# A change to a kernel

A Trainium2 kernel in raw Bass. Each change is traced through the code before it is run; then its result is given, and at the end why.

## The inputs

The reference program's inputs, by name, type and shape:

~~~text
x: float32 [32, 128, 512]
ctx_512: float32 [32, 128, 128]
g_xattn: float32 [1]
g_ffn: float32 [1]
L0_ffn_Wg1: float32 [8, 512]
L0_ffn_Wg2: float32 [8, 8]
L0_ffn_Wup: float32 [8, 256, 512]
L0_ffn_bup: float32 [8, 256]
L0_ffn_Wdown: float32 [8, 512, 256]
L0_ffn_bdown: float32 [8, 512]
~~~

## The kernel

This version passes the check below. Parts that the changes do not touch are left out, as marked.

~~~python
import concourse.bass as bass
from concourse import mybir
from contextlib import ExitStack
F32 = mybir.dt.float32
F32R = mybir.dt.float32r
BF16 = mybir.dt.bfloat16
I32 = mybir.dt.int32
U32 = mybir.dt.uint32
ALU = mybir.AluOpType
ACT = mybir.ActivationFunctionType
X_AXIS = mybir.AxisListType.X
P = 128
B, S, D = 32, 128, 512
KV, G, HD = 8, 4, 16
H = KV * G
E, HE = 8, 256
DC, HC = D // P, HE // P
# ... lines 18 to 24 stand in the diff
GROUPS = STAGES * E
KNOWN = 5
SURE = (KNOWN + 1) * E
PAIR = 2 * E
PAD = 64
REGION = B * S + P
ROWS = E * REGION
TILES = 2 * B + E - 1
EARLY = 2 * SEG[0] - (E - 1)
MIDDLE = 2 * SEG[KNOWN - 1]
PARTS = ((0, MIDDLE), (MIDDLE, TILES))
# ... lines 36 to 44 left out
O_LOAD, O_NORM, O_S, O_ST, O_OUT, O_GATE, O_ROUTE, O_SLOT = range(8)
# ... lines 46 to 50 left out
RING = 4
LOADS = 4
def valid(b, n=B):
    return not isinstance(b, int) or 0 <= b < n
def wait(eng, sem, value):
    if not isinstance(value, int) or value > 0:
        eng.wait_ge(sem, value)
# ... lines 58 to 62 left out
def level_of(m):
    return next(n for n in SEG if m < n)
# ... lines 65 to 75 left out
def block_kernel(nc, x_d, ctx_d, gx_d, gf_d, wg1_d, wg2_d, w_d, bup_d, bdn_d, out_d):
# ... lines 77 to 80 left out
    with top:
        def sb(name, shape, dt, stack=top):
            return stack.enter_context(nc.sbuf_tensor(name, shape, dt))
        def sem(name):
            return top.enter_context(nc.semaphore(name))
        slot_all = sb("slot_all", [P, 2 * B], F32)
        gap_all = sb("gap_all", [P, B], F32)
        filled = sb("filled", [P, (B + 1) * E], F32)
# ... lines 89 to 91 left out
        ident_f = sb("ident_f", [P, P], F32)
        tile_no = sb("tile_no", [P, 1], F32)
        e_no = sb("e_no", [P, E], F32)
# ... lines 95 to 116 left out
        v_aug = [sb(f"v_aug{i}", [P, KV * 32], F32, p1) for i in range(RING)]
        probs = sb("probs", [P, KV * G * S], F32, p1)
        o_sb = sb("o_sb", [P, G * S], F32, p1)
        nm_parts = sb("nm_parts", [P, D], BF16, p1)
# ... lines 121 to 123 left out
        tooth = sb("tooth", [P, PAIRS], F32, p1)
        parity = sb("parity", [P, 2], F32, p1)
        pick = [sb(f"pick{i}", [P, P], BF16, p1) for i in range(2)]
        ident_b = sb("ident_b", [P, P], BF16, p1)
        before = sb("before", [P, P], BF16, p1)
        ones_b = sb("ones_b", [P, P], BF16, p1)
# ... lines 130 to 157 left out
        cap = sb("cap", [P, GROUPS], F32, p1)
# ... lines 159 to 176 left out
        from_slot = sb("from_slot", [P, LEVELS * PAIR], F32, pt)
        back = sb("back", [P, LEVELS * PAIR], F32, pt)
        back_by = sb("back_by", [P, LEVELS * PAIR], F32, pt)
        shift = sb("shift", [P, 2 * B], F32, pt)
        newest = [sb(f"newest{i}", [P, PAD + GROUPS], F32, pt) for i in range(2)]
        cells = sb("cells", [P, (LEVELS - 1) * 2 * GAP * PAIR], F32, pt)
        pt.close()
        r_in += [sb(f"r_in{i}", [P, D], F32, p2) for i in range(1, RRING)]
        y1 = [sb(f"y1_{i}", [P, D], F32, p2) for i in range(YRING)]
        y2 = [sb(f"y2_{i}", [P, D], F32, p2) for i in range(YRING)]
        p2.close()
        p12.close()
        s_ps = top.enter_context(nc.psum_tensor("s_ps", [P, 2 * HALF], F32))
        st_ps = top.enter_context(nc.psum_tensor("st_ps", [P, 2 * HALF], F32))
        bank_q, bank_a, bank_b, bank_c = (top.enter_context(nc.psum_tensor(f"bank_{n}", [P, 512], F32)) for n in "qabc")
        bank = [s_ps[:, 0:512], s_ps[:, 512:1024], st_ps[:, 0:512], st_ps[:, 512:1024],
# ... lines 193 to 199 stand in the diff
        w_loaded = sem("w_loaded")
        w_hi_done, w_lo_done = sem("w_hi_done"), sem("w_lo_done")
        n_stats, n_mv, n_ve, n_rs, n_done = (sem(f"n_{n}") for n in ("stats", "mv", "ve", "rs", "done"))
        v_done, parity_done, pick_done = sem("v_done"), sem("parity_done"), sem("pick_done")
        qt_done, kt_done, qt_copied, kt_copied = sem("qt_done"), sem("kt_done"), sem("qt_copied"), sem("kt_copied")
        s_done, max_done = sem("s_done"), sem("max_done")
        nm_hi, nm_lo, nmt_done, nmt_copied = sem("nm_hi"), sem("nm_lo"), sem("nmt_done"), sem("nmt_copied")
        st_done = [sem(f"st_done{i}") for i in range(2)]
        exp_done = [sem(f"exp_done{i}") for i in range(2)]
        pv_done, o_copied, on_done = sem("pv_done"), sem("o_copied"), sem("on_done")
        rden_done, att_done, res_done = (sem(n) for n in ("rden_done", "att_done", "res_done"))
        res_stored = [sem(f"res_stored{i}") for i in range(2)]
        o_stats, o_mv, o_ve, o_rs, z_done = (sem(n) for n in ("o_stats", "o_mv", "o_ve", "o_rs", "z_done"))
        zt_done, zt_copied, lg1_done, th_done, lg2_done, lg_copied = (
            sem(n) for n in ("zt_done", "zt_copied", "lg1_done", "th_done", "lg2_done", "lg_copied"))
        top_done, idx_done, idxf_done, masks_done, m12_done, gap_done = (
            sem(n) for n in ("top_done", "idx_done", "idxf_done", "masks_done", "m12_done", "gap_done"))
        rank_done, pos_done, run_done, slot_done, sloti_done, slotall_done = (
            sem(n) for n in ("rank_done", "pos_done", "run_done", "slot_done", "sloti_done", "slotall_done"))
        scattered = [sem(f"scattered{i}") for i in range(RING)]
        bup_loaded, bdn_loaded, late_half, late_done = (
            sem(n) for n in ("bup_loaded", "bdn_loaded", "late_half", "late_done"))
        tab_step, zero_done, ends_done, pads_done, exp2_done, coef_step, rows_done = (
            sem(n) for n in ("tab_step", "zero_done", "ends_done", "pads_done", "exp2_done", "coef_step", "rows_done"))
        tab_in = [sem(f"tab_in{i}") for i in range(2)]
        tile_loaded = [sem(f"tile_loaded{i}") for i in range(RING)]
        ft_done, zh_done, zl_done, up_done, u_done, tanh_done, h_done = (
            sem(n) for n in ("ft_done", "zh_done", "zl_done", "up_done", "u_done", "tanh_done", "h_done"))
        ht_done, hh_done, hl_done, dn_done, y_done = (sem(n) for n in ("ht_done", "hh_done", "hl_done", "dn_done", "y_done"))
        y_stored = [sem(f"y_stored{i}") for i in range(2)]
        held = [sem(f"held{i}") for i in range(1)]
        y1_loaded = [sem(f"y1_loaded{i}") for i in range(YRING)]
        y2_loaded = [sem(f"y2_loaded{i}") for i in range(YRING)]
        r_loaded = [sem(f"r_loaded{i}") for i in range(RRING)]
        mix1, scaled, mix2 = sem("mix1"), sem("scaled"), sem("mix2")
        stored = [sem(f"stored{i}") for i in range(RRING)]
# ... lines 236 to 246 left out
        def _(sp):
            def first_tiles():
                for b in range(SEG[0] - RING, SEG[0]):
# ... lines 250 to 254 left out
            def step(s, u):
                if s == SOLO:
                    sp.wait_ge(pv_done, 2 * B)
                    sp.wait_ge(on_done, 2 * B)
                    sp.dma_start(bdn[:, :], bdn_d.to_broadcast([P, E * D])).then_inc(bdn_loaded, 16)
# ... lines 260 to 266 left out
                b, p = s - O_OUT, (u - O_OUT) % 2
# ... lines 268 to 279 left out
                if s == SOLO - 2:
# ... lines 281 to 285 left out
                    sp.dma_start(bup[:, :], bup_d.to_broadcast([P, E * HE])).then_inc(bup_loaded, 16)
# ... lines 287 to 303 left out
            for s in range(TSTEPS):
# ... lines 305 to 313 left out
                if valid(t, TILES):
                    sp.wait_ge(y_done, t + 1)
                    sp.dma_start(y_d[t * P:(t + 1) * P, :], y_sb[p][:, :]).then_inc(y_stored[p], 16)
                if s == 6:
                    scattered_all(sp)
                    sp.wait_ge(pads_done, 16 * E)
                    load_tile(EARLY)
                if 6 <= s < 6 + RING - 1:
# ... lines 322 to 328 stand in the diff
                            sp.wait_ge(res_stored[b % 2], ring2(b, b % 2))
                    load_residual(s - 20)
                for m in mixed_at(s - 3):
                    store_mixed(m)
                for m in mixed_at(s - 6):
                    if m + RRING < B:
                        load_residual(m + RRING)
            for q in range(RRING):
                sp.wait_ge(stored[q], 16 * len(range(q, B, RRING)))
        @block.gpsimd
        def _(pool):
            g = nc.gpsimd
            def hold(i, n):
# ... lines 342 to 379 stand in the diff
                ins.then_inc(tab_step, 1)
            def then(ins):
                step_of(ins)
                pool.wait_ge(tab_step, link[0])
            def tiles_up(caps, counts):
                then(g.tensor_scalar(caps, counts, 1.0 / P, 0.5 - 0.5 / P, ALU.mult, ALU.add))
                then(g.tensor_scalar(caps, caps, UP, None, ALU.add))
                then(g.tensor_scalar(caps, caps, -UP, None, ALU.add))
            def count_tiles(lo, hi):
                if lo == 0:
                    then(g.tensor_tensor(cap[:, 0:E], filled[:, SEG[0] * E:(SEG[0] + 1) * E], filled[:, 0:E],
                                         ALU.subtract))
# ... lines 392 to 400 stand in the diff
                        by_stage(cap, at, hi),
                        filled[:, first:first + (hi - at) * GAP * E].rearrange("p (j n) -> p j n", j=hi - at)[:, :, 0:E],
                        bases(hi - at), ALU.subtract))
            def add_up(t, n, down):
                while n > down:
                    n //= 2
                    then(g.tensor_tensor(t[..., 0:n], t[..., 0:n], t[..., n:2 * n], ALU.add))
            def sum_step(i, far, n):
                then(g.tensor_tensor(scan[1 - i][:, PAD:PAD + n], scan[i][:, PAD:PAD + n],
                                     scan[i][:, PAD - far:PAD + n - far], ALU.add))
            def highest_yet(a, b, pad, n, far):
                while far < n:
                    here, there = a[:, pad:pad + n], b[:, pad:pad + n]
                    then(g.tensor_tensor(there, a[:, pad - far:pad + n - far], here, ALU.subtract))
                    then(g.tensor_scalar(there, there, 0.0, None, ALU.max))
                    then(g.tensor_tensor(there, there, here, ALU.add))
                    a, b, far = b, a, 2 * far
                return a[:, pad:pad + n]
            def table(i, n):
                size = (SURE, GROUPS)[i]
                full = 1 << (size - 2).bit_length()
                lo, hi = PARTS[i]
                stages = size // E
                tend = scan[1][:, PAD:PAD + size]
                if n == 0:
                    count_tiles(*((0, KNOWN + 1), (KNOWN + 1, STAGES))[i])
                if n == 1:
                    at = cap[:, (0, SURE)[i]:size]
                    then(g.tensor_scalar(at, at, 1.0 / P, 0.5 - 0.5 / P, ALU.mult, ALU.add))
                    then(g.tensor_scalar(at, at, UP, None, ALU.add))
                    then(g.tensor_scalar(at, at, -UP, None, ALU.add))
                if n == 2:
# ... lines 433 to 435 left out
                    step_of(g.tensor_copy(scan[0][:, PAD:PAD + E], cap[:, 0:E]))
                    then(g.tensor_tensor(scan[0][:, PAD + E:PAD + size], cap[:, E:size], cap[:, 0:size - E],
                                         ALU.subtract))
# ... lines 439 to 444 left out
                if n == 5:
                    then(g.tensor_tensor(row0[:, 0:size], cap[:, 0:size], tend, ALU.subtract))
                    then(g.tensor_scalar(row0[:, 0:size], row0[:, 0:size], float(P), None, ALU.mult))
                    then(g.tensor_tensor(by_stage(row0, 0, stages), by_stage(row0, 0, stages), bases(stages), ALU.add))
                if n == 6:
                    then(g.tensor_tensor(drop[:, 0:size - 1], row0[:, 1:size], row0[:, 0:size - 1], ALU.subtract))
                    then(g.memset(over[:, size - 1:full], 0.0))
                    then(g.tensor_scalar(over[:, 0:size - 1], tend[:, 0:size - 1], tile_no[:, 0:1], None, ALU.is_le))
                if n == 7:
                    then(g.tensor_tensor(over[:, 0:size - 1], over[:, 0:size - 1], drop[:, 0:size - 1], ALU.mult))
                    add_up(over, full, 8)
                if n == 8:
                    add_up(over, 8, 1)
                    then(g.tensor_scalar(tile_row[:, :], tile_no[:, :], float(P), row0[:, 0:1], ALU.mult, ALU.add))
                    then(g.tensor_tensor(tile_row[:, :], tile_row[:, :], over[:, 0:1], ALU.add))
                    if i == 1:
                        then(g.tensor_scalar(tile_sum[:, :], tile_no[:, :], tend[:, GROUPS - 1:GROUPS], None,
                                             ALU.is_lt))
                        then(g.tensor_tensor(tile_row[:, :], tile_row[:, :], tile_sum[:, :], ALU.mult))
                if n == 9:
                    then(g.tensor_copy(col_r[:, :], tile_row[:, :]))
                    g.dma_start(tab_r[0:1, lo:hi], col_r[lo:hi, :]).then_inc(tab_in[i], 16)
                    then(g.tensor_scalar(over[:, 0:E], filled[:, 0:E], tile_row[:, 0:1], None, ALU.is_le))
                if n == 10:
                    add_up(over, E, 1)
                    then(g.tensor_scalar(over[:, 0:1], over[:, 0:1], -1.0, None, ALU.add))
                    then(g.tensor_copy(col_e[:, :], over[:, 0:1]))
                    g.dma_start(tab_e[0:1, lo:hi], col_e[lo:hi, :]).then_inc(tab_in[i], 16)
            def by_stage(t, lo=0, hi=STAGES):
                return t[:, lo * E:hi * E].rearrange("p (j e) -> p j e", e=E)
            def bases(n):
                return filled[:, 0:E].unsqueeze(1).to_broadcast([P, n, E])
            def newest_tiles():
# ... lines 478 to 481 left out
                step_of(g.tensor_copy(first[:, 0:E], cap[:, 0:E]))
                then(g.tensor_tensor(first[:, E:GROUPS], cap[:, E:GROUPS], cap[:, 0:GROUPS - E], ALU.subtract))
                then(g.tensor_scalar(first, first, 0.0, None, ALU.is_gt))
                then(g.tensor_tensor(first, first, tend, ALU.mult))
                then(g.tensor_tensor(low[:, :], cap[:, :], highest_yet(newest[0], newest[1], PAD, GROUPS, E),
                                     ALU.subtract))
                then(g.tensor_scalar(low[:, :], low[:, :], float(P), None, ALU.mult))
                then(g.tensor_tensor(by_stage(low), by_stage(low), bases(STAGES), ALU.add))
            def pairs_of(t):
                return t[:, :].rearrange("p (j e c) -> p j e c", e=E, c=2)
            def ways_back():
                step_of(g.tensor_copy(pairs_of(from_slot)[:, :, :, 0], bases(LEVELS)))
                then(g.tensor_scalar(pairs_of(from_slot)[:, :, :, 1], by_stage(cap, 0, LEVELS), float(P), None, ALU.mult))
                step_of(g.tensor_copy(pairs_of(back)[:, :, :, 0], by_stage(low, 0, LEVELS)))
                step_of(g.tensor_copy(pairs_of(back)[:, :, :, 1], by_stage(row0, 1)))
                then(g.tensor_tensor(pairs_of(from_slot)[:, :, :, 1], pairs_of(from_slot)[:, :, :, 1], bases(LEVELS),
                                     ALU.add))
                then(g.tensor_tensor(back_by[:, 1:LEVELS * PAIR], back[:, 1:LEVELS * PAIR],
                                     back[:, 0:LEVELS * PAIR - 1], ALU.subtract))
                then(g.tensor_copy(back_by[:, :].rearrange("p (j c) -> p j c", c=PAIR)[:, :, 0],
                                   back[:, :].rearrange("p (j c) -> p j c", c=PAIR)[:, :, 0]))
            def rows_of(lo, hi):
                first, last = (SEG[lo - 1] if lo else 0), SEG[hi - 1]
                nj, each = hi - lo, 2 * (last - first) // (hi - lo)
                cols = slice(2 * first, 2 * last)
                c = cells[:, 0:nj * each * PAIR].rearrange("p (j n c) -> p j n c", j=nj, c=PAIR)
                def per_level(t):
                    return (t[:, lo * PAIR:hi * PAIR].rearrange("p (j c) -> p j c", c=PAIR).unsqueeze(2)
                            .to_broadcast([P, nj, each, PAIR]))
                then(g.tensor_tensor(
                    c, slot_all[:, cols].rearrange("p (j n) -> p j n", j=nj).unsqueeze(3).to_broadcast(
                        [P, nj, each, PAIR]), per_level(from_slot), ALU.subtract))
                then(g.tensor_scalar(c, c, 0.0, None, ALU.is_ge))
                then(g.tensor_tensor(c, c, per_level(back_by), ALU.mult))
                add_up(c, PAIR, 1)
                then(g.tensor_tensor(shift[:, cols].rearrange("p (j n) -> p j n", j=nj),
                                     slot_all[:, cols].rearrange("p (j n) -> p j n", j=nj), c[:, :, :, 0],
                                     ALU.subtract))
                g.tensor_copy(rows_all[:, cols], shift[:, cols]).then_inc(rows_done, 1)
            def step(s, u):
                b0 = s - O_LOAD
                b1 = s - O_NORM
                b5, p5_, q5 = s - O_GATE, (u - O_GATE) % 2, (u - O_GATE) % RING
                b7, q7 = s - O_SLOT, (u - O_SLOT) % RING
                if valid(b1):
                    pool.wait_ge(w_hi_done, b1 + 1)
                    g.tensor_tensor(w_lo[:, bass.ds(b1 * WCHUNK, WCHUNK)], wst[:, :],
                                    w_hi[:, bass.ds(b1 * WCHUNK, WCHUNK)].bitcast(F32),
                                    ALU.subtract).then_inc(w_lo_done, 1)
                if valid(b5):
                    pool.wait_ge(res_loaded[p5_], ring2(b5, p5_))
                    pool.wait_ge(att_done, 2 * b5 + 2)
                    g.tensor_tensor(x_res[p5_][:, :], x_res[p5_][:, :], z[q5][:, :], ALU.add).then_inc(res_done, 1)
                    if TAB0 <= s < TAB0 + 11:
                        if s == TAB0:
                            pool.wait_ge(run_done, SEG[KNOWN - 1])
                        table(0, s - TAB0)
                    pool.wait_ge(o_mv, b5 + 1)
                    g.tensor_tensor(ve_o[:, :], mv_o[:, 1:2], eps[:, :], ALU.add).then_inc(o_ve, 1)
# ... lines 541 to 544 left out
                    hold(0, b7)
                    for j in range(2):
                        g.indirect_dma_start(
                            out=slots_d, out_offset=bass.IndirectOffsetOnAxis(ap=slot_i[q7][:, j:j + 1], axis=0),
                            in_=z[q7][:, :], in_offset=None).then_inc(scattered[q7], 16)
                if valid(b0):
                    pool.wait_ge(n_mv, b0 + 1)
                    wait(pool, n_done, b0)
# ... lines 553 to 558 stand in the diff
                    g.memset(r_in[0][:, :], 0.0).then_inc(zero_done, 1)
            pipeline(step, STEPS, RING)
            pool.wait_ge(run_done, B)
            for n in range(11):
                table(1, n)
            pool.wait_ge(slotall_done, B)
            scattered_all(pool)
            for b in range(B - 2, B):
                pool.wait_ge(res_stored[b % 2], ring2(b, b % 2))
# ... lines 568 to 574 stand in the diff
            def gather(m, n):
                for j, (y, done, read) in enumerate(((y2, y2_loaded, mix1), (y1, y1_loaded, mix2))):
                    if m - YRING < LATE:
                        wait(pool, read, m - YRING + 1)
                    else:
                        pool.wait_ge(late_done, m - YRING - LATE + 1)
                    g.indirect_dma_start(out=y[m % YRING][:, :], out_offset=None,
                                         in_=y_d[0:tiles_through(n) * P, :],
                                         in_offset=bass.IndirectOffsetOnAxis(
                                             ap=rows_all[:, 2 * m + 1 - j:2 * m + 2 - j], axis=0)
                                         ).then_inc(done[m % YRING], 16)
            for s in range(TSTEPS):
                for m in mixed_at(s - 2):
                    if m >= LATE:
                        continue
                    pool.wait_ge(r_loaded[m % RRING], 16 * (m // RRING + 1))
                    pool.wait_ge(mix1, m + 1)
                    g.tensor_tensor(r_in[m % RRING][:, :], r_in[m % RRING][:, :], y1[m % YRING][:, :],
# ... lines 593 to 599 stand in the diff
        @block.scalar
        def _(act):
            a = nc.scalar
            act.dma_start(gates_raw[:, 0:1], gx_d.rearrange("(a n) -> a n", a=1).to_broadcast([P, 1])).then_inc(const_dma, 16)
            act.dma_start(gates_raw[:, 1:2], gf_d.rearrange("(a n) -> a n", a=1).to_broadcast([P, 1])).then_inc(const_dma, 16)
# ... lines 605 to 613 stand in the diff
                a.activation(th_sb[:, :], bank_c[0:E, 0:S], ACT.Tanh).then_inc(th_done, 1)
            def gate_rows(b):
                act.wait_ge(zt_done, b + 1)
                wait(act, lg1_done, b)
                a.activation(z_t[:, :], bank_c[:, :], ACT.Copy).then_inc(zt_copied, 1)
            def step(s, u):
                b1, p1_, r1 = s - O_NORM, (u - O_NORM) % 2, (u - O_NORM) % RING
                b3, p3_ = s - O_ST, (u - O_ST) % 2
                b4 = s - O_OUT
                b5 = s - O_GATE
                b6 = s - O_ROUTE
                def exps(b, half, i):
# ... lines 626 to 629 left out
                    a.activation(out, st_ps[:, :].rearrange("t (k n) -> t k n", k=2), ACT.Exp,
                                 scale=HD ** -0.5).then_inc(exp_done[half], 1)
# ... lines 632 to 646 left out
                if valid(b1):
                    act.wait_ge(c_loaded[p1_], ring2(b1, p1_))
                    wait(act, pv_done, 2 * (b1 - 3))
                    a.activation(v_aug[r1][:, :].rearrange("p (k c) -> p k c", c=32)[:, :, 0:HD],
                                 c_in[p1_][:, :].rearrange("p (k d) -> p k d", d=HD), ACT.Copy,
                                 scale=gates[:, 0:1]).then_inc(v_done, 1)
                if valid(b3):
                    exps(b3, 0, 0)
                if valid(b1):
                    act.wait_ge(kt_done, b1 + 1)
                    wait(act, st_done[1], 2 * (b1 - 4) + 2)
                    for i in range(2):
                        a.activation(k_t[r1][:, i * P:(i + 1) * P], bank_c[:, 0:P], ACT.Copy,
                                     scale=parity[:, i:i + 1]).then_inc(kt_copied, 1)
                    act.wait_ge(qt_done, b1 + 1)
                    a.activation(q_t[r1][:, :], bank_q[:, :], ACT.Copy).then_inc(qt_copied, 1)
                if valid(b4):
                    o_out(b4, 1)
                if valid(b3):
                    exps(b3, 0, 1)
                if valid(b5):
                    gate_rows(b5)
# ... lines 669 to 724 left out
            hidden(0)
            tile_tanh(1)
            gate_tanh(B - 1)
            for s in range(4, TSTEPS):
                tile_step(s)
                if s == 6:
                    act.wait_ge(gap_done, B)
                    a.activation(egap[:, :], gap_all[:, :], ACT.Exp).then_inc(exp2_done, 1)
# ... lines 733 to 746 stand in the diff
                v.reciprocal(rden[:, :].rearrange("p (g k) -> p g k", g=G), o[:, :, :, HD]).then_inc(rden_done, 1)
            def attend(b, q, grp):
                o = bank_b[:, :].rearrange("p (g k c) -> p g k c", g=G, c=32)
                dve.wait_ge(rden_done, 2 * b + grp + 1)
                if grp == 0:
                    wait(dve, scattered[q], ring4(b - RING, q, 32))
                v.tensor_tensor(
                    z[q][:, :].rearrange("p (k g d) -> p g k d", g=G, d=HD)[:, :, 4 * grp:4 * grp + 4, :],
                    o[:, :, :, 0:HD],
                    rden[:, :].rearrange("p (g k) -> p g k", g=G).unsqueeze(3).to_broadcast([P, G, 4, HD]),
                    ALU.mult).then_inc(att_done, 1)
            link = [0]
            def then(ins):
                link[0] += 1
                ins.then_inc(coef_step, 1)
                dve.wait_ge(coef_step, link[0])
            def weights_of_choices(n):
                if n == 0:
                    dve.wait_ge(exp2_done, 1)
                    then(v.tensor_scalar(coef[0][:, :], egap[:, :], 1.0, None, ALU.add))
                if n == 1:
                    then(v.reciprocal(coef[0][:, :], coef[0][:, :]))
                if n == 2:
                    dve.wait_ge(gate_ready, 1)
                    then(v.tensor_scalar(coef[0][:, :], coef[0][:, :], gates[:, 1:2], None, ALU.mult))
                if n == 3:
                    v.tensor_tensor(coef[1][:, :], coef[0][:, :], egap[:, :], ALU.mult).then_inc(coef_step, 1)
            def both_masks(b, p):
                dve.wait_ge(masks_done, 2 * b + 2)
                v.tensor_tensor(m12[p][:, :], m1[p][:, :], m2[p][:, :], ALU.add).then_inc(m12_done, 1)
            def place(b):
                dve.wait_ge(rank_done, b + 1)
                wait(dve, run_done, b)
                v.tensor_tensor(pos[:, :], bank_b[:, 0:E], filled[:, bass.ds(b * E, E)], ALU.add).then_inc(pos_done, 1)
                v.tensor_tensor(filled[:, bass.ds(b * E + E, E)], filled[:, bass.ds(b * E, E)],
                                bank_b[:, E:2 * E], ALU.add).then_inc(run_done, 1)
            def slots(b, p):
                dve.wait_ge(pos_done, b + 1)
                v.tensor_tensor_reduce(out=junk[:, 0:E], in0=m1[p][:, :], in1=pos[:, :], scale=1.0,
                                       scalar=0.0, op0=ALU.mult, op1=ALU.add,
                                       accum_out=slot_f[:, 0:1]).then_inc(slot_done, 1)
                v.tensor_tensor_reduce(out=junk[:, E:2 * E], in0=m2[p][:, :], in1=pos[:, :], scale=1.0,
                                       scalar=0.0, op0=ALU.mult, op1=ALU.add,
# ... lines 790 to 799 left out
            def choices(b, p):
                dve.wait_ge(top_done, b + 1)
                v.tensor_tensor(gap_all[:, bass.ds(b, 1)], top8[:, 1:2], top8[:, 0:1],
                                ALU.subtract).then_inc(gap_done, 1)
# ... lines 804 to 807 left out
            def masks(b, p):
                dve.wait_ge(idxf_done, b + 1)
                v.tensor_scalar(m1[p][:, :], e_no[:, :], idxf[:, 0:1], None,
                                ALU.is_equal).then_inc(masks_done, 1)
                v.tensor_scalar(m2[p][:, :], e_no[:, :], idxf[:, 1:2], None,
                                ALU.is_equal).then_inc(masks_done, 1)
            def step(s, u):
                b0, p0_ = s - O_LOAD, (u - O_LOAD) % 2
                b1, p1_ = s - O_NORM, (u - O_NORM) % 2
                b2, p2_ = s - O_S, (u - O_S) % 2
                b3, p3_ = s - O_ST, (u - O_ST) % 2
                b4, q4 = s - O_OUT, (u - O_OUT) % RING
# ... lines 820 to 822 left out
                def maxima(j):
# ... lines 824 to 827 left out
                    v.tensor_reduce(out, s_ps[:, :].rearrange("s (r g c t) -> s r g c t", r=2, g=2, c=2),
                                    X_AXIS, ALU.max, negate=True).then_inc(max_done, 1)
                if valid(b3):
                    hi, lo = (nm_parts[:, :].rearrange("s (n c) -> s n c", c=HD)[:, :, j:j + 1] for j in range(2))
# ... lines 832 to 834 left out
                    v.tensor_copy(hi, src).then_inc(nm_hi, 1)
                    dve.wait_ge(nm_hi, b3 + 1)
                    v.tensor_tensor(lo, src, hi, ALU.subtract).then_inc(nm_lo, 1)
# ... lines 838 to 847 left out
                if valid(b1):
                    dve.wait_ge(n_rs, b1 + 1)
                    wait(dve, qt_done, b1)
                    v.tensor_scalar(q_perm[:, :].rearrange("s (g k d) -> s k g d", g=G, d=HD),
                                    x_in[p1_][:, :].rearrange("s (k g d) -> s k g d", g=G, d=HD),
                                    mv_n[:, 0:1], rs_n[:, :], ALU.subtract, ALU.mult).then_inc(n_done, 1)
# ... lines 854 to 870 left out
                if valid(b5):
                    dve.wait_ge(o_rs, b5 + 1)
                    v.tensor_scalar(z[q5][:, :], x_res[p5_][:, :], mv_o[:, 0:1], rs_o[:, :], ALU.subtract,
                                    ALU.mult).then_inc(z_done, 1)
# ... lines 875 to 884 left out
                if valid(b2):
                    maxima(3)
                if valid(b0):
                    dve.wait_ge(x_loaded[p0_], ring2(b0, p0_))
                    v.bn_stats(st_n[:, :], x_in[p0_][:, :]).then_inc(n_stats, 1)
                if valid(b0):
                    dve.wait_ge(n_stats, b0 + 1)
                if valid(b6):
# ... lines 893 to 898 stand in the diff
            expert = {}
            def experts(t):
                if valid(t, TILES) and t not in expert:
                    dve.wait_ge(tab_in[0 if t < MIDDLE else 1], 32)
                    last = min(t + LOADS, MIDDLE if t < MIDDLE else TILES)
                    _, found = nc.values_load_multi_w_load_instructions(
                        tab_e[0:1, t:last], engines=[mybir.EngineType.DVE], min_val=0, max_val=E - 1,
                        skip_runtime_bounds_check_because="an entry counts the true ones of E comparisons, less one")
                    expert.update(zip(range(t, last), found))
            def hidden_rest(t):
# ... lines 909 to 911 left out
                v.tensor_tensor(hl[p][:, :], bank[4 + p][:, 0:HE], hh[p][:, :].bitcast(F32),
                                ALU.subtract).then_inc(hl_done, 1)
            def rows_rest(t):
# ... lines 915 to 917 left out
                v.tensor_tensor(zl[p][:, :], bank[p][:, :], zh[p][:, :].bitcast(F32),
                                ALU.subtract).then_inc(zl_done, 1)
            def biased(t):
# ... lines 921 to 925 left out
                v.tensor_tensor(u_sb[p][:, :], bank[2 + p][:, 0:HE], bup[:, bass.ds(expert[t] * HE, HE)],
                                ALU.add).then_inc(u_done, 1)
            def out_rows(t):
# ... lines 929 to 933 left out
                v.scalar_tensor_tensor(y_sb[p][:, :], bank[4 + p][:, :], 0.5, bdn[:, bass.ds(expert[t] * D, D)],
                                       ALU.mult, ALU.add).then_inc(y_done, 1)
            def gated(t):
# ... lines 937 to 939 left out
                v.scalar_tensor_tensor(t_sb[p][:, :], t_sb[p][:, :], 1.0, u_sb[p][:, :], ALU.add,
                                       ALU.mult).then_inc(h_done, 1)
            def mixed_late(m):
# ... lines 943 to 945 left out
                v.scalar_tensor_tensor(r_in[r][:, :], y2[y][:, :], coef[1][:, m:m + 1], r_in[r][:, :],
                                       ALU.mult, ALU.add).then_inc(late_half, 1)
                dve.wait_ge(late_half, i + 1)
                dve.wait_ge(y1_loaded[y], 16 * (m // YRING + 1))
                v.scalar_tensor_tensor(r_in[r][:, :], y1[y][:, :], coef[0][:, m:m + 1], r_in[r][:, :],
                                       ALU.mult, ALU.add).then_inc(late_done, 1)
            def tile_step(s):
# ... lines 953 to 965 left out
                for m in mixed_at(s - 1):
# ... lines 967 to 971 left out
                    v.scalar_tensor_tensor(y1[m % YRING][:, :], y1[m % YRING][:, :], coef[0][:, m:m + 1],
                                           y2[m % YRING][:, :], ALU.mult, ALU.add).then_inc(mix1, 1)
# ... lines 974 to 990 left out
            v.tensor_scalar(z[b % RING][:, :], x_res[p][:, :], mv_o[:, 0:1], rs_o[:, :], ALU.subtract,
                            ALU.mult).then_inc(z_done, 1)
# ... lines 993 to 1021 left out
            v.tensor_copy(ends[:, :], filled[:, B * E:(B + 1) * E]).then_inc(ends_done, 1)
            for s in range(5, TSTEPS):
                tile_step(s)
        @block.tensor
        def _(pe):
            t_ = nc.tensor
            def turn_over(n):
                for _ in range(n):
# ... lines 1030 to 1037 stand in the diff
                pe.wait_ge(zt_copied, b + 1)
                for c in range(DC):
                    last = t_.matmul(bank_c[0:E, 0:S], wg1[:, c * E:(c + 1) * E], z_t[:, P * c:P * c + P],
                                     start=(c == 0), stop=(c == DC - 1))
                last.then_inc(lg1_done, 1)
            def gate_second(b):
                pe.wait_ge(th_done, b + 1)
                t_.matmul(bank_c[:, 0:E], th_sb[:, :], wg2[:, :], start=True, stop=True).then_inc(lg2_done, 1)
            def rank(b, p):
                pe.wait_ge(m12_done, b + 1)
                t_.matmul(bank_b[:, 0:E], before[:, :], m12[p][:, :], start=True, stop=True)
                t_.matmul(bank_b[:, E:2 * E], ones_b[:, :], m12[p][:, :], start=True,
                          stop=True).then_inc(rank_done, 1)
            def gate_rows(q):
                for c in range(DC):
                    last = t_.transpose(bank_c[:, P * c:P * c + P], z[q][:, P * c:P * c + P], ident_f[:, :])
                last.then_inc(zt_done, 1)
            def step(s, u):
                b1, p1_ = s - O_NORM, (u - O_NORM) % 2
                b2, r2 = s - O_S, (u - O_S) % RING
                b3, p3_, r3 = s - O_ST, (u - O_ST) % 2, (u - O_ST) % RING
                b4, p4_, r4 = s - O_OUT, (u - O_OUT) % 2, (u - O_OUT) % RING
# ... lines 1060 to 1063 left out
                def weighted_sum(b, r, grp):
# ... lines 1065 to 1067 left out
                    for j in range(4):
                        k = 4 * grp + j
                        last = t_.matmul(bank_a[32 * j:32 * j + 32, :], v_aug[r][:, 32 * k:32 * k + 32],
                                         probs[:, k * G * S:(k + 1) * G * S], start=True, stop=True,
                                         tile_position=(0, 32 * j))
                    last.then_inc(pv_done, 1)
                def rows_back(b, grp):
                    pe.wait_ge(o_copied, 2 * b + grp + 1)
                    for g_ in range(G):
                        last = t_.transpose(bank_b[:, P * g_:P * g_ + P], o_sb[:, S * g_:S * g_ + S], ident_f[:, :])
                    last.then_inc(on_done, 1)
                def scores(j):
# ... lines 1080 to 1082 left out
                    def part(gg):
                        for rr in range(2):
                            row, g_ = ROWS32 * (2 * half + rr), 2 * i + gg
                            last = t_.matmul(s_ps[:, HALF * rr + 2 * P * gg:HALF * rr + 2 * P * (gg + 1)],
# ... lines 1087 to 1089 left out
                        return last
# ... lines 1091 to 1109 left out
                                      q_t[r][row:row + ROWS32, :], start=True, stop=False, tile_position=(row, 0))
                    if valid(b2):
                        part(1).then_inc(s_done, 1)
                    if valid(b):
                        for rr in range(2):
                            row = ROWS32 * (2 * over + rr)
                            last = t_.matmul(st_ps[:, HALF * rr:HALF * (rr + 1)], pick[i][row:row + ROWS32, :],
# ... lines 1117 to 1124 stand in the diff
                if valid(b3):
                    pe.wait_ge(nm_lo, b3 + 1)
                    pe.wait_ge(qt_copied, b2 + 1 if valid(b2) else B)
                    for g_ in range(G):
                        last = t_.transpose(bank_q[:, :].bitcast(BF16)[:, P * g_:P * g_ + P],
# ... lines 1130 to 1136 stand in the diff
                    rank(b7, p7_)
                if valid(b6):
                    gate_second(b6)
                if valid(b4):
                    weighted_sum(b4, r4, 0)
                scores(2)
                if valid(b4):
                    if valid(b7):
# ... lines 1145 to 1149 left out
                if valid(b1):
# ... lines 1151 to 1155 left out
                    t_.transpose(bank_c[:, 0:P], c_in[p1_][:, :], ident_f[:, :]).then_inc(kt_done, 1)
                    if s < O_OUT:
# ... lines 1158 to 1163 left out
                    for g_ in range(G):
                        last = t_.transpose(bank_q[:, P * g_:P * g_ + P], q_perm[:, P * g_:P * g_ + P], ident_f[:, :])
                    last.then_inc(qt_done, 1)
                    if s < O_OUT:
                        turn_over(SPIN_NEXT)
                scores(3)
                if O_S <= s < O_OUT:
# ... lines 1171 to 1183 left out
            def tile_rows(t):
                p, r = t % 2, t % RING
                pe.wait_ge(tile_loaded[r], ring4(t, r, 16))
                for c in range(DC):
                    last = t_.transpose(bank[p][:, P * c:P * c + P], z_s[r][:, P * c:P * c + P], ident_f[:, :])
                last.then_inc(ft_done, 1)
            def hidden(t):
# ... lines 1191 to 1193 left out
                for c in range(HC):
                    last = t_.transpose(bank[4 + p][:, P * c:P * c + P], t_sb[p][:, P * c:P * c + P], ident_f[:, :])
                last.then_inc(ht_done, 1)
            def up(t):
# ... lines 1198 to 1200 left out
                for c in range(DC):
# ... lines 1202 to 1204 left out
                    last = t_.matmul(o, zl[p][:, P * c:P * c + P], w_hi[:, cols], start=False, stop=(c == DC - 1))
                last.then_inc(up_done, 1)
            def down(t):
# ... lines 1208 to 1210 left out
                for c in range(HC):
# ... lines 1212 to 1214 left out
                    last = t_.matmul(o, hl[p][:, P * c:P * c + P], w_hi[:, cols], start=False, stop=(c == HC - 1))
                last.then_inc(dn_done, 1)
# ... lines 1217 to 1290 left out
~~~

## The check

Each version is built for the chip and then run in the instruction-level simulator with its race detector on. The run must end, and the outputs must be finite and agree with the reference within bounds. A version can fail by a data race, a semaphore race, a deadlock, NaN or inf, wrong values, a read of memory that it has not written, or a refusal by the build. The simulator fills memory that was never written with NaN and refuses most reads of bytes that still belong to an earlier tile.

## Change 1, to the kernel above

~~~diff
--- before.py
+++ after.py
@@ -18,7 +18,7 @@
 PAIRS = KV // 2
 ROWS32 = 2 * HD
 HALF = G * P
-SEG = tuple(range(8, B + 1, 2))
+SEG = tuple(range(8, B, 2)) + (B - 1, B)
 GAP = SEG[1] - SEG[0]
 LEVELS = len(SEG)
 STAGES = LEVELS + 1
@@ -193,7 +193,7 @@
                 bank_q[:, :], bank_a[:, :], bank_b[:, :], bank_c[:, :]]
         const_ready = sem("const_ready")
         const_dma = sem("const_dma")
-        gate_ready, spin_ready = sem("gate_ready"), sem("spin_ready")
+        gate_ready, spin_ready, const_more = sem("gate_ready"), sem("spin_ready"), sem("const_more")
         x_loaded = [sem(f"x_loaded{i}") for i in range(2)]
         c_loaded = [sem(f"c_loaded{i}") for i in range(2)]
         res_loaded = [sem(f"res_loaded{i}") for i in range(2)]
@@ -322,7 +322,7 @@
                     load_tile(EARLY + s - 5)
                 if 20 <= s < 20 + RRING:
                     if s == 20:
-                        sp.wait_ge(rows_done, 2)
+                        sp.wait_ge(rows_done, 3)
                         scattered_all(sp)
                         sp.wait_ge(pads_done, 16 * E)
                         for b in range(B - 2, B):
@@ -342,38 +342,39 @@
                 wait(pool, held[i], n)
                 g.tensor_tensor(tock[:, i:i + 1], tick[:, :], tick[:, :], ALU.mult).then_inc(held[i], 1)
             g.memset(spin[:, :], 0.0).then_inc(spin_ready, 1)
-            g.memset(ident_f[:, :], 0.0).then_inc(const_ready, 1)
-            g.memset(ident_b[:, :], 0.0).then_inc(const_ready, 1)
-            g.memset(before[:, :], 0.0).then_inc(const_ready, 1)
-            g.memset(ones_b[:, :], 1.0).then_inc(const_ready, 1)
             g.memset(minus_half[:, :], -0.5).then_inc(const_ready, 1)
             g.memset(eps[:, :], EPS).then_inc(const_ready, 1)
             g.memset(tick[:, :], 1.0).then_inc(const_ready, 1)
+            g.memset(ident_f[:, :], 0.0).then_inc(const_ready, 1)
+            g.memset(tooth[:, :], 1.0).then_inc(const_ready, 1)
             for i in range(RING):
                 g.memset(v_aug[i][:, :], 0.0).then_inc(const_ready, 1)
-            g.memset(nm_parts[:, :], 0.0).then_inc(const_ready, 1)
-            g.memset(tooth[:, :], 1.0).then_inc(const_ready, 1)
-            g.iota(filled[:, 0:E], [[REGION, E]], base=0, channel_multiplier=0,
-                   allow_small_or_imprecise_dtypes=True).then_inc(const_ready, 1)
-            g.iota(tile_no[:, :], [[0, 1]], base=0, channel_multiplier=1,
-                   allow_small_or_imprecise_dtypes=True).then_inc(const_ready, 1)
-            g.iota(e_no[:, :], [[1, E]], base=0, channel_multiplier=0,
-                   allow_small_or_imprecise_dtypes=True).then_inc(const_ready, 1)
-            pool.wait_ge(const_ready, 16)
-            for m in (ident_f, ident_b):
-                g.affine_select(out=m[:, :], in_=m[:, :], compare_op=ALU.not_equal, fill=1.0, base=0,
-                                pattern=[[-1, P]], channel_multiplier=1).then_inc(const_ready, 1)
-            g.affine_select(out=before[:, :], in_=before[:, :], compare_op=ALU.is_ge, fill=1.0, base=0,
+            pool.wait_ge(const_ready, 9)
+            g.affine_select(out=ident_f[:, :], in_=ident_f[:, :], compare_op=ALU.not_equal, fill=1.0, base=0,
                             pattern=[[-1, P]], channel_multiplier=1).then_inc(const_ready, 1)
             g.affine_select(out=tooth[:, :], in_=tooth[:, :], compare_op=ALU.is_ge, fill=0.0, base=-HD,
                             pattern=[[-ROWS32, PAIRS]], channel_multiplier=1).then_inc(parity_done, 1)
             pool.wait_ge(parity_done, 1)
             g.affine_select(out=tooth[:, :], in_=tooth[:, :], compare_op=ALU.is_ge, fill=0.0, base=ROWS32 - 1,
                             pattern=[[ROWS32, PAIRS]], channel_multiplier=-1).then_inc(parity_done, 1)
-            last = g.memset(v_aug[0][:, :].rearrange("p (k c) -> p k c", c=32)[:, :, HD:HD + 1], 1.0)
-            for i in range(1, RING):
-                last = g.memset(v_aug[i][:, :].rearrange("p (k c) -> p k c", c=32)[:, :, HD:HD + 1], 1.0)
-            last.then_inc(const_ready, 1)
+            for i in range(RING):
+                g.memset(v_aug[i][:, :].rearrange("p (k c) -> p k c", c=32)[:, :, HD:HD + 1], 1.0
+                         ).then_inc(const_ready, 1)
+            def more_constants():
+                for t in (ident_b, before, nm_parts):
+                    g.memset(t[:, :], 0.0).then_inc(const_more, 1)
+                g.memset(ones_b[:, :], 1.0).then_inc(const_more, 1)
+                g.iota(filled[:, 0:E], [[REGION, E]], base=0, channel_multiplier=0,
+                       allow_small_or_imprecise_dtypes=True).then_inc(const_more, 1)
+                g.iota(tile_no[:, :], [[0, 1]], base=0, channel_multiplier=1,
+                       allow_small_or_imprecise_dtypes=True).then_inc(const_more, 1)
+                g.iota(e_no[:, :], [[1, E]], base=0, channel_multiplier=0,
+                       allow_small_or_imprecise_dtypes=True).then_inc(const_more, 1)
+                pool.wait_ge(const_more, 7)
+                g.affine_select(out=ident_b[:, :], in_=ident_b[:, :], compare_op=ALU.not_equal, fill=1.0, base=0,
+                                pattern=[[-1, P]], channel_multiplier=1).then_inc(const_more, 1)
+                g.affine_select(out=before[:, :], in_=before[:, :], compare_op=ALU.is_ge, fill=1.0, base=0,
+                                pattern=[[-1, P]], channel_multiplier=1).then_inc(const_more, 1)
             link = [0]
             def step_of(ins):
                 link[0] += 1
@@ -392,9 +393,9 @@
                     then(g.tensor_scalar(cap[:, 0:E], cap[:, 0:E], float(1 - P), None, ALU.add))
                 at = max(lo, 1)
                 first = SEG[at - 1] * E
-                if hi == STAGES:
-                    then(g.tensor_tensor(cap[:, (hi - 1) * E:hi * E], filled[:, B * E:(B + 1) * E], filled[:, 0:E],
-                                         ALU.subtract))
+                while SEG[hi - 2] > B - 2:
+                    then(g.tensor_tensor(cap[:, (hi - 1) * E:hi * E], filled[:, SEG[hi - 2] * E:(SEG[hi - 2] + 1) * E],
+                                         filled[:, 0:E], ALU.subtract))
                     hi -= 1
                 if hi > at:
                     then(g.tensor_tensor(
@@ -553,6 +554,8 @@
                     g.tensor_tensor(ve_n[:, :], mv_n[:, 1:2], eps[:, :], ALU.add).then_inc(n_ve, 1)
                     pool.wait_ge(n_ve, b0 + 1)
                     g.tensor_tensor(rs_n[:, :], ve_n[:, :], minus_half[:, :], ALU.pow).then_inc(n_rs, 1)
+                if s == 0:
+                    more_constants()
                 if s == SOLO:
                     pool.wait_ge(st_done[1], 2 * B)
                     pool.wait_ge(on_done, 2 * B)
@@ -568,7 +571,8 @@
             newest_tiles()
             ways_back()
             rows_of(0, 1)
-            rows_of(1, LEVELS)
+            rows_of(1, LEVELS - 2)
+            rows_of(LEVELS - 2, LEVELS)
             def stored_through(n):
                 for p in range(2):
                     pool.wait_ge(y_stored[p], ring2(n - 1 - (n - 1 - p) % 2, p))
@@ -593,7 +597,7 @@
                                     ALU.add).then_inc(mix2, 1)
                 for m in mixed_at(s + 4):
                     if m == 0:
-                        pool.wait_ge(rows_done, 2)
+                        pool.wait_ge(rows_done, 3)
                     if m == 0 or m in SEG:
                         stored_through(tiles_through(level_of(m)))
                     gather(m, level_of(m))
@@ -605,9 +609,9 @@
             act.dma_start(wg1[:, :], wg1_d).then_inc(const_dma, 16)
             act.dma_start(wg2[:, :], wg2_d).then_inc(const_dma, 16)
             act.wait_ge(const_dma, 64)
-            act.wait_ge(const_ready, 20)
             a.activation(gates[:, :], gates_raw[:, :], ACT.Tanh).then_inc(gate_ready, 1)
             act.wait_ge(gate_ready, 1)
+            act.wait_ge(const_ready, 14)
             def gate_tanh(b):
                 act.wait_ge(lg1_done, b + 1)
                 wait(act, lg2_done, b)
@@ -733,14 +737,14 @@
         @block.vector
         def _(dve):
             v = nc.vector
-            dve.wait_ge(const_ready, 20)
-            dve.wait_ge(parity_done, 2)
-            v.tensor_reduce(parity[:, 1:2], tooth[:, :], X_AXIS, ALU.add).then_inc(parity_done, 1)
-            dve.wait_ge(parity_done, 3)
-            v.tensor_scalar(parity[:, 0:1], parity[:, 1:2], -1.0, 1.0, ALU.mult, ALU.add).then_inc(parity_done, 1)
-            dve.wait_ge(parity_done, 4)
-            for i in range(2):
-                v.tensor_copy(pick[i][:, :], parity[:, i:i + 1].to_broadcast([P, P])).then_inc(pick_done, 1)
+            def parities():
+                dve.wait_ge(parity_done, 2)
+                v.tensor_reduce(parity[:, 1:2], tooth[:, :], X_AXIS, ALU.add).then_inc(parity_done, 1)
+                dve.wait_ge(parity_done, 3)
+                v.tensor_scalar(parity[:, 0:1], parity[:, 1:2], -1.0, 1.0, ALU.mult, ALU.add).then_inc(parity_done, 1)
+                dve.wait_ge(parity_done, 4)
+                for i in range(2):
+                    v.tensor_copy(pick[i][:, :], parity[:, i:i + 1].to_broadcast([P, P])).then_inc(pick_done, 1)
             def weights_sum(b, grp):
                 o = bank_b[:, :].rearrange("p (g k c) -> p g k c", g=G, c=32)
                 dve.wait_ge(on_done, 2 * b + grp + 1)
@@ -893,6 +897,9 @@
                     choices_out(b6)
                 if valid(b0):
                     v.bn_aggr(mv_n[:, :], st_n[:, :]).then_inc(n_mv, 1)
+                if s == 0:
+                    parities()
+                    dve.wait_ge(const_more, 9)
                 if valid(b6):
                     masks(b6, p6_)
             pipeline(step, SOLO, RING)
@@ -1030,8 +1037,7 @@
                     t_.matmul(bank_a[:, :], spin[:, 0:P], spin[:, :], start=True, stop=True)
             pe.wait_ge(spin_ready, 1)
             turn_over(SPIN_FIRST)
-            pe.wait_ge(const_ready, 20)
-            pe.wait_ge(pick_done, 2)
+            pe.wait_ge(const_ready, 14)
             def gate_first(b):
                 if b == 0:
                     pe.wait_ge(const_dma, 64)
@@ -1117,8 +1123,11 @@
                                              nm_t[p][row:row + ROWS32, :], start=False, stop=True,
                                              tile_position=(row, 0))
                         last.then_inc(st_done[over], 1)
+                if s == O_S:
+                    pe.wait_ge(const_more, 9)
+                    pe.wait_ge(pick_done, 2)
                 scores(0)
-                if s < O_OUT:
+                if O_S <= s < O_OUT:
                     turn_over(SPIN_NEXT)
                 if valid(b6):
                     gate_first(b6)
@@ -1130,7 +1139,7 @@
                                             nm_parts[:, P * g_:P * g_ + P], ident_b[:, :])
                     last.then_inc(nmt_done, 1)
                 scores(1)
-                if s < O_OUT:
+                if O_S <= s < O_OUT:
                     turn_over(SPIN_NEXT)
                 if valid(b7):
                     pe.wait_ge(att_done, 2 * b5 + 2 if valid(b5) else 2 * B)
~~~

### Trace

1. The hunks, in order.
   - `SEG` gains an entry, so LEVELS, STAGES and GROUPS grow, and with them `cap`, `from_slot`, `back`, `back_by`, `newest` and `cells`.
   - The semaphore `const_more` is added.
   - SP's `rows_done` wait goes from 2 to 3.
   - The pool prologue keeps 9 constants, and the rest move into `more_constants()`.
   - `count_tiles` uses a `while` for its last stages.
   - Pool calls `more_constants()` at `s == 0`.
   - `rows_of` is called three times.
   - Pool's `rows_done` wait becomes 3.
   - ACT's `const_ready` wait becomes 14 and moves behind the Tanh.
   - DVE's parity block becomes `parities()`, called at `s == 0`, followed by a wait for `const_more` 9.
   - PE's start waits for `const_ready` 14. Its `pick_done` and `const_more` waits go to `s == O_S`, and two spins are restricted.

2. `SEG`. Before: 8, 10, ..., 32, which is 13 entries, STAGES 14, GROUPS 112. After: 8, ..., 30, 31, 32, which is 14 entries, STAGES 15, GROUPS 120. GAP stays 2, SURE 48, and MIDDLE 2*16 = 32. `full` is `1 << (118).bit_length()` = 128, and for 112 it is also 128. The distances E, 2E, ... in `highest_yet` are 8, 16, 32, 64 for both sizes, inside PAD = 64. A scan over 120 needs far 1 to 64, seven steps, as 112 did. The space grows by 192 bytes for the three pair tables, 256 for `cells`, 64 for `newest` and a few dozen per other GROUPS-sized tile. The total cannot be formed from the printed lines.

3. `count_tiles(6, 15)`: does the `while` index correctly? With hi = 15, SEG[13] = 32 > 30, so `cap[112:120]` takes `filled` row 32. With hi = 14, SEG[12] = 31, so `cap[104:112]` takes row 31. With hi = 13, SEG[11] = 30 stops it. The rest spans 7 stages from row SEG[5] = 18, columns 144 to 256 of 264, giving rows 18, 20, ..., 30. For (0, 6), SEG[4] = 16 skips the loop. Every operation is followed by `then`'s wait, and `run_done` B precedes table 1. It closes.

4. `rows_of`. (0,1): first 0, last 8, each 16, cells 256 columns. (1,12): first 8, last 30, nj 11, each 4, cells 704. (12,14): first 30, last 32, nj 2, each 2, cells 64, columns 60 to 64. `cells` holds 13*4*16 = 832. The three calls give `rows_done` = 3, and both printed waits ask 3. Reuse of `cells` lies behind `then`. The closing `tensor_copy` reads only its own columns of `shift`, which the next call does not write. In the mapping, block 30 uses level 12: `cap[12]` counts tiles at row 30 and `row0` stage 13 holds the overflow, so the pair tables agree. `tiles_through` and `mixed_at` are left out.

5. Pool prologue counts. Five memsets and four `v_aug` memsets give 9, which the wait asks. `ident_f`'s select gives 10 and four column memsets give 14, which ACT and PE ask. Before: 16 + 3 + 1 = 20, which agrees with the old constant. `minus_half`, `eps` and `tick` lie behind the wait for 9. `const_more`: three zero memsets, `ones_b` and three iotas make 7, and two selects make 9. All are Pool increments, and the thresholds cannot be met by a different subset of 14 or 9. The operands are old ones on the same engine.

6. Can `s == 0` deadlock? Pool waits `n_mv` 1, which DVE raises by `bn_aggr` before `parities()`. Pool then computes `n_rs` and runs `more_constants()`, whose only wait is on its own 7. DVE's `parity_done` 2 comes from Pool's prologue. PE at `O_S` waits for DVE and Pool work of step 0. No cycle appears.

7. Who reads the moved constants first? `nm_parts` is written by DVE at b3 = 0 (s = 3), after DVE's wait for 9. `ident_b`, `before` and `ones_b` are read by PE from s = 3 on, after its wait at s = 2. `e_no` and `filled[:, 0:E]` are read by DVE in later steps. `tile_no` is read by Pool itself, behind its wait for 7. `pick` is read by PE after `pick_done` 2 at s = 2. These close.

8. `parity` has another reader, ACT: `a.activation(k_t[r1][:, i * P:(i + 1) * P], bank_c[:, 0:P], ACT.Copy, scale=parity[:, i:i + 1])`. O_NORM is 1, so the first trip is at s = 1, one step before `O_S` = 2. Which wait orders DVE's writes of `parity` before it? ACT waits `const_ready` 14 (Pool only), `c_loaded` (a DMA), and `kt_done` 1. The waits for `pv_done` and `st_done` have non-positive values there and vanish.

9. Before the change, `kt_done` carried the order: PE executed `pe.wait_ge(pick_done, 2)` ahead of its whole pipeline, and DVE issues `pick` only after `dve.wait_ge(parity_done, 4)`. So `kt_done` 1 implied a finished `parity`. After it, the printed waits that PE has passed at s = 1 are only `spin_ready` and `const_ready` 14, both Pool signals. Its `t_.transpose(bank_c[:, 0:P], c_in[p1_][:, :], ident_f[:, :])` reads a DMA tile and a Pool constant, neither depending on DVE.

10. Could the order come another way? `n_done` is raised by DVE at s = 1, after `parities()`, but it feeds `q_perm`, whose transposes and `qt_done` follow `kt_done`. ACT's `qt_done` wait stands behind both `k_t` copies. ACT's `v_aug` copy uses `gates`, not DVE. Lines 1151 to 1155 of PE and 632 to 646 of ACT are left out and could hold an unseen link, but no printed line supplies one. The overview page of the Trainium skill says engines run in parallel and synchronize only through semaphores, so ACT's position in the pipeline supplies nothing.

11. Timing at s = 1: DVE must await the x DMA, two statistics operations, then reduce and compute `parity`; ACT awaits the context DMA, a copy and one transpose. Either can come first. An early read would meet unwritten memory, but even a late one is unordered with the write.

12. PE's other early uses: `ident_f` lies behind 14, and the remaining spins use `spin` and `bank_a` as before. Removing spins at s < 2 removes no wait.

13. Weighing: the segment arithmetic, the `rows_done` counts and the constant counts close. The open fault is ACT's read of `parity` at s = 1 against DVE's two writes, since the `pick_done` gate that ordered them moved to s = 2. An unordered pair is expected to be flagged as a data race, with a NaN or an unwritten read behind it as the schedule-dependent symptom. The remaining doubt is the left-out waits ahead of `kt_done`.

Verdict before the run: it fails with a data race (chance of passing: 21 in 100).

### Result

The version failed with a data race.

~~~text
RaceCondition: Single-core race (core 0)
READ(parity) without proper synchronization with prior op WRITE(parity) which is DVE instruction #4, but this READ is only synchronized with DVE instructions through #0.
Prior Instruction I-5038 : DVE TensorScalarPtr wait:S[parity_done]>=3 out=[dt.float32@parity_set:[[2, 128], [1, 1]]] in=[dt.float32@parity_set+1:[[2, 128], [1, 1]], -1, 1] op0=AluOpType.mult reverse0=False op1=AluOpType.add reverse1=False apply_transpose=False is_tensor_scalar_addr=False is_scalar_tensor_tensor=False is_tensor_tensor_scan=False negate_second_output=False  update:S[parity_done]++1
Current Instruction I-2313 : ACT Activation wait:S[kt_done]>=1 out=[dt.float32@k_t0_set:[[256, 128], [1, 128]]] in=[dt.float32@bank_c_set:[[512, 128], [1, 128]], 0, dt.float32@parity_set:[[2, 128], [1, 1]], 0] func=ActivationFunctionType.Copy  update:S[kt_copied]++1
~~~

## Trying a fix

Step 8 found this fault: the ACT Activation reading parity into k_t0 waits only for kt_done 1, while TensorScalarPtr writes column 0. A repair needs parity_done 4, DVE's last increment, before the first k_t copy; waiting there leaves the prologue moves intact.

~~~diff
--- before.py
+++ after.py
@@ -658,4 +658,6 @@
                     exps(b3, 0, 0)
                 if valid(b1):
+                    if s == O_NORM:
+                        act.wait_ge(parity_done, 4)
                     act.wait_ge(kt_done, b1 + 1)
                     wait(act, st_done[1], 2 * (b1 - 4) + 2)
~~~

Four increments of parity_done exist, two by Pool and two by DVE, so a wait for 4 follows both writes of parity and leaves no uncounted increment. Later ACT trips follow in program order. DVE raises the last one at s == 0 and Pool's two come from its prologue, so no printed wait closes a cycle. No space is added. The remaining risk is a fault hidden behind this one, in the left-out lines or in the new SEG mapping. Chance of passing: 85 in 100.

The patched version passed the check.

The run confirms that ACT's wait for `parity_done` 4 cures the reported race; the patched version was not run on a chip. It adds the order that the two first `k_t` copies need, since they read both columns of `parity`, and undoes no part of the change. "A repair needs parity_done 4" is too strong: a wait of ACT for `pick_done` 1 would also order the read, since DVE issues the `pick` copies only after its own wait for `parity_done` 4.

## Why change 1 failed

The Trainium skill's overview page gives the rule that decides the case: engines run in parallel and synchronize only through semaphores. Before the change ACT had no wait of its own for `parity`. PE's start-up wait for `pick_done` protected the read, passed on through PE's later signal. A chip could therefore scale the first `k_t` by stale bytes (not run).

The trace in hindsight. The forecast was right. Step 9 decided it, and steps 8 and 10 support it. Recounted and agreeing: 14 `SEG` entries, GROUPS 120, the 832 elements of `cells`, `rows_done` 3, and the thresholds 9, 14, 7 and 9. Step 10 left lines 1151 to 1155 and 632 to 646 open; the message settles that they hold no link from the `parity` write to this read. The patched version keeps the rest of the change, and its pass settles step 2's unformed space total and step 4's unseen `tiles_through` and `mixed_at` for this check. Step 11's early read, with unwritten bytes as its symptom, did not show in a run.

To carry over. When a start-up wait on one engine is moved later, list the other engines that got the same order only through that engine's later signals, and check on each of them the first use of every buffer the wait covered.
